# A change to a kernel

A Trainium2 kernel in raw Bass. Each change is traced through the code before it is run; then its result is given, and at the end why.

## The kernel

This version passes the check below. Parts that the changes do not touch are left out, as marked.

~~~python
from contextlib import ExitStack
import concourse.bass as bass
from concourse import mybir
F32 = mybir.dt.float32
I32 = mybir.dt.int32
ALU = mybir.AluOpType
ACT = mybir.ActivationFunctionType
AX_X = mybir.AxisListType.X
P = 128
NB = 32
SK = 77
D = 128
PAIRS = NB // 2
NH = 16
# ... lines 15 to 18 left out
NE1 = 16
SF = 512
# ... lines 21 to 28 stand in the diff
    stats, mv, v, h, y, t = scratch
    for k in range(n):
# ... lines 31 to 50 left out
    for wait in before_write:
        dve.wait_ge(*wait)
# ... lines 53 to 80 stand in the diff
        self.th_ready, self.th_done = sem("th_ready"), sem("th_done")
        self.y_ready, self.y_done = sem("y_ready"), sem("y_done")
def build(nc, a, out, stages="ABCD"):
    with ExitStack() as ctx:
        def sb(name, shape, dt=F32):
            return ctx.enter_context(nc.sbuf_tensor(name, shape, dt))
        def sem(name):
            return ctx.enter_context(nc.semaphore(name))
        ps = ctx.enter_context(nc.psum_tensor("ps", [P, 8, 512], F32))
        x_res = sb("x_res", [P, NB, D])
        ctxT = sb("ctxT", [P, NB * SK])
        ident = sb("ident", [P, P])
# ... lines 93 to 100 left out
        xh = sb("xh", [P, 2, D])
        xhT = sb("xhT", [P, 2 * P])
        qT = sb("qT", [P, C0, 2 * P])
        kbd = sb("kbd", [P, 2, C0, 2 * SK])
        vv = sb("vv", [SK, 2, C0 * P])
        sc = sb("sc", [P, 2, NH * SK])
# ... lines 107 to 111 left out
        xf = sb("xf", [P, 2, D])
        xfT = sb("xfT", [P, P])
# ... lines 114 to 132 stand in the diff
        ne_small = sb("ne_small", [P, 4, NH])
        w1 = sb("w1", [P, 4, D])
# ... lines 135 to 147 left out
        o1T = qT[:, 3, 0:P]
        xs = qT[:, 4, 0:2 * P].rearrange("p (s d) -> p s d", s=2)
# ... lines 150 to 170 stand in the diff
        kz = sem("kbd_zeroed")
        cp_ready = sem("cpair_ready")
# ... lines 173 to 181 left out
        xf_done, xf_stored = sem("xf_done"), [sem("xf_stored0"), sem("xf_stored1")]
        rt_ready, rt_done = sem("rt_ready"), sem("rt_done")
        rl_ready, rl_done = sem("rl_ready"), sem("rl_done")
        out_done = sem("out_done")
        ld_moe0 = sem("ld_moe0")
        ones_set = sem("ones_set")
        order_set = sem("order_set")
# ... lines 189 to 194 stand in the diff
            "xh", "xt", "xt_moved", "q", "q_moved", "k", "k_moved", "k_masked", "v", "v_moved", "v_spread", "s", "masked", "max", "sub",
            "exp", "sum", "rinv", "p", "t", "pt", "ot", "ot_moved", "wo", "wo_part", "x", "xf", "rt", "rt_moved", "rt_kept", "rl",
            "rl_moved", "top", "top_exp", "score", "xs")}
        xs_stored = [sem("xs_stored0"), sem("xs_stored1")]
        sh = {k: sem("sh_" + k) for k in ("gate", "up", "act", "h", "down", "added")}
        y1_loaded, final_done = [sem(f"y1_loaded{g}") for g in range(NB // GROUP)], sem("final_done")
        block = ctx.enter_context(nc.Block())
        @block.sync
        def _(sp):
# ... lines 204 to 223 left out
            sp.dma_start(bv1[:, :], a["bv1"].rearrange("(o n) -> o n", o=1).broadcast_to([SK, D])).then_inc(ld_small, 16)
            sp.dma_start(bo1[:, :], a["bo1"].rearrange("(o n) -> o n", o=1).broadcast_to([P, D])).then_inc(ld_small, 16)
# ... lines 226 to 274 stand in the diff
            def normalise(b, s):
                pool.wait_ge(rinv_done, b + 1)
                p = sc[:, s, :].rearrange("p (h k) -> p h k", h=NH)
                nc.gpsimd.tensor_tensor(p, p, rinv[:, s, :].unsqueeze(2).broadcast_to([P, NH, SK]), ALU.mult).then_inc(p_done, 1)
# ... lines 279 to 281 left out
            with pool.Fori(0, PAIRS - 1) as i:
                pool.wait_ge(v_ready, 4 * i + 4)
                copy_contexts(i + 1)
# ... lines 285 to 323 stand in the diff
                pool.wait_ge(c["k_moved"], i + 1)
                if not (isinstance(b, int) and b < 2):
# ... lines 326 to 337 left out
            def normalise1(b, s):
                pool.wait_ge(c["rinv"], b + 1)
                p = sc[:, s, :].rearrange("p (h k) -> p h k", h=NH)
                nc.gpsimd.tensor_tensor(p, p, rinv[:, s, :].unsqueeze(2).broadcast_to([P, NH, SK]), ALU.mult).then_inc(c["p"], 1)
# ... lines 342 to 347 stand in the diff
            pool.wait_ge(ld_small, 16 * SMALL_LOADS)
# ... lines 349 to 357 stand in the diff
                if not last:
# ... lines 359 to 364 stand in the diff
                keep_xT(b0)
                if not last:
                    mask_keys(b1 + 2, i + 1, 1)
                    normalise1(b0 + 2, 0)
                    spread_values(b1 + 2, 1)
# ... lines 370 to 381 stand in the diff
                act.wait_ge(xt_ready, i + 1)
                nc.scalar.copy(xhT[:, :], ps[:, 5, 0:2 * P]).then_inc(xt_done, 1)
# ... lines 384 to 404 left out
            def body(i, first=False, last=False):
# ... lines 406 to 438 left out
            body(0, first=True)
# ... lines 440 to 486 stand in the diff
                    nc.scalar.copy(dst, src).then_inc(done, 1)
# ... lines 488 to 519 left out
            def body1(i, first=False, last=False):
# ... lines 521 to 561 left out
            body1(0, first=True)
# ... lines 563 to 569 stand in the diff
                    act.wait_ge(sh["gate"], 4 * g + k + 1)
                    if not (isinstance(g, int) and g == 0 and k < 2):
# ... lines 572 to 578 stand in the diff
            def norm_inputs(i):
                free = () if isinstance(i, int) and i == 0 else ((xt_ready, i),)
                rows = [x_res[:, bass.ds(2 * i + s, 1), :].rearrange("p o d -> p (o d)") for s in range(2)]
                layernorm(dve, rows, [xh[:, s, :] for s in range(2)], ln_a, free).then_inc(xh_done, 1)
            def move_k(i):
                for n, (c0, c1, bank) in enumerate(((0, 3, 7), (3, 6, 5), (6, 8, 6))):
                    dve.wait_ge(k_ready, 3 * i + n + 1)
                    m = c1 - c0
                    for half in range(2):
                        lo = 64 * half
                        for s in range(2):
                            src = ps[lo:lo + 64, bank, 0:m * 2 * SK].rearrange("p (c s k) -> p c s k", c=m, s=2)[:, :, s, :]
                            last = nc.vector.tensor_tensor(kbd[lo:lo + 64, s, c0:c1, half * SK:(half + 1) * SK], src,
# ... lines 592 to 625 left out
            def residual_and_norm(i, s):
# ... lines 627 to 629 left out
                dve.wait_ge(wo_ready, b + 1)
# ... lines 631 to 637 stand in the diff
                subtract_max(b1, 1)
                if not last:
                    norm_inputs(i + 1)
                move_oT(b0, 0)
                sums(b1, 1)
                move_oT(b0, 1)
                residual_and_norm(i, 0)
                if not last:
                    move_k(i + 1)
                    move_v(b0 + 2, 0, (7, 5))
                    subtract_max(b0 + 2, 0)
                move_oT(b1, 0)
                if not last:
                    sums(b0 + 2, 0)
                move_oT(b1, 1)
                residual_and_norm(i, 1)
                if not last:
                    move_v(b1 + 2, 1, (5, 6))
# ... lines 656 to 670 left out
            def route(L, logits, first_expert):
                ne, nt, n = L.ne, L.tiles, NB * L.ne
                count = [0]
                def then(ins):
                    count[0] += 1
                    ins.then_inc(L.step, 1)
                    dve.wait_ge(L.step, count[0])
# ... lines 678 to 684 left out
                incl, pos = grid(L.slots + 2), grid(L.slots + 1)
# ... lines 686 to 703 left out
                if L.slots == 2:
# ... lines 705 to 711 left out
                    then(nc.vector.tensor_tensor(e2, z, p2, ALU.add))
                    then(nc.vector.reciprocal(e2, e2))
# ... lines 714 to 720 stand in the diff
                fill, begin, end = (ne_small[:, k, 0:ne] for k in range(3))
                then(nc.vector.tensor_tensor(pos, incl, totals, ALU.subtract))
                then(nc.vector.tensor_scalar(rt_int[:, 0:ne], incl[:, NB - 1, :], (P - 1) / 2, 1.0 / P, ALU.add, ALU.mult))
                then(nc.vector.tensor_copy(fill, rt_int[:, 0:ne]))
                then(nc.vector.tensor_tensor_scan(end, ones[:, 0:ne], fill, 0.0, ALU.mult, ALU.add))
# ... lines 726 to 797 stand in the diff
            nc.vector.tensor_scalar(ne_small[:, 3, :], iota[:, 0:NH], -1.0, float(NE0), ALU.mult, ALU.add).then_inc(order_set, 1)
# ... lines 799 to 805 stand in the diff
                row = x_res[:, bass.ds(b, 1), :].rearrange("p o d -> p (o d)")
                dve.wait_ge(yin_loaded[s], 32 * (i + 1))
                nc.vector.scalar_tensor_tensor(out=row, in0=yin[:, s, 0, :], scalar=topw[:, 0, bass.ds(b, 1)], in1=row,
                                               op0=ALU.mult, op1=ALU.add).then_inc(comb_part, 1)
# ... lines 810 to 814 left out
            def norm_inputs1(i):
# ... lines 816 to 818 left out
                free = () if isinstance(i, int) and i == 0 else ((c["xt"], i),)
                layernorm(dve, [row_of(2 * i + s) for s in range(2)], [xh[:, s, :] for s in range(2)], ln_a, free).then_inc(c["xh"], 1)
            def subtract_max1(b, s):
# ... lines 822 to 825 left out
                for k, n in enumerate((6, 6, 4)):
                    last = nc.vector.tensor_tensor(d[:, 6 * k:6 * k + n, :], ps[:, k, 0:n * SK].rearrange("p (h k) -> p h k", h=n),
# ... lines 828 to 838 left out
            def residual_and_norm1(i, s):
# ... lines 840 to 846 left out
                free = () if isinstance(i, int) and i == 0 else ((c["rt"], b - 1),)
# ... lines 848 to 860 left out
                nc.vector.tensor_scalar(xs[:, s, :], xf[:, s, :], score[:, 3:4], None, ALU.mult).then_inc(c["xs"], 1)
            def body1(i, first=False, last=False):
                b0, b1_ = 2 * i, 2 * i + 1
                subtract_max1(b1_, 1)
                if not last:
                    norm_inputs1(i + 1)
                sums1(b1_, 1)
                if not first:
                    top_logit(b0 - 1)
                    scale_rows(i - 1, 1)
                residual_and_norm1(i, 0)
                if not last:
                    subtract_max1(b0 + 2, 0)
                    sums1(b0 + 2, 0)
                top_logit(b0)
                scale_rows(i, 0)
                residual_and_norm1(i, 1)
                if last:
                    top_logit(b1_)
                    scale_rows(i, 1)
# ... lines 881 to 901 left out
            dve.wait_ge(c["t"], 4 * NB)
# ... lines 903 to 910 stand in the diff
                    dve.wait_ge(sh["act"], 4 * g + k + 1)
                    dve.wait_ge(sh["up"], 4 * g + k + 1)
                    if k == 0 and not (isinstance(g, int) and g == 0):
                        dve.wait_ge(sh["down"], g)
                    nc.vector.tensor_tensor(shared_h[:, k, :], ps[:, 2 * s + 1, :], shared_gate[:, s, :], ALU.mult).then_inc(sh["h"], 1)
                dve.wait_ge(sh["down"], g + 1)
# ... lines 917 to 929 stand in the diff
            def transpose_inputs(i):
# ... lines 931 to 1012 left out
            def body(i, first=False, last=False):
# ... lines 1014 to 1050 left out
            with pe.Fori(1, PAIRS - 1) as i:
                body(i)
            body(PAIRS - 1, last=True)
# ... lines 1054 to 1135 stand in the diff
                pe.wait_ge(c["xh"], i + 1)
# ... lines 1137 to 1196 left out
            def body1(i, first=False, last=False):
# ... lines 1198 to 1233 left out
            body1(0, first=True)
            with pe.Fori(1, PAIRS - 1) as i:
# ... lines 1236 to 1244 stand in the diff
                    s = k % 2
                    if not (isinstance(g, int) and g == 0 and k < 2):
                        pe.wait_ge(sh["h"], 4 * g + k - 1)
                    nc.tensor.matmul(ps[:, 2 * s, :], shg[:, k * P:(k + 1) * P], rows, start=True, stop=True).then_inc(sh["gate"], 1)
                    nc.tensor.matmul(ps[:, 2 * s + 1, :], shu[:, k * P:(k + 1) * P], rows, start=True, stop=True).then_inc(sh["up"], 1)
                pe.wait_ge(sh["h"], 4 * g + 4)
                if not (isinstance(g, int) and g == 0):
                    pe.wait_ge(sh["added"], g)
                for t in range(GROUP):
                    for k in range(4):
# ... lines 1255 to 1271 stand in the diff
    return {
        "x": d["x"], "ctxT": np.ascontiguousarray(d["ctx_1024"].reshape(-1, D).T), "ident": np.eye(P, dtype=np.float32),
# ... lines 1274 to 1298 left out
~~~

## The check

Each version is built for the chip and then run in the instruction-level simulator with its race detector on. The run must end, and the outputs must be finite and agree with the reference within bounds. A version can fail by a data race, a semaphore race, a deadlock, NaN or inf, wrong values, a read of memory that it has not written, or a refusal by the build. The simulator fills memory that was never written with NaN and refuses most reads of bytes that still belong to an earlier tile.

## Change 1, to the kernel above

~~~diff
--- before.py
+++ after.py
@@ -21,8 +21,10 @@
 GROUP = 4
 EPS = 1e-5
 SMALL_LOADS = 11
+TURN = 8
+HALF = TURN // 2
+EARLY = 5
 RSQRT_MAGIC = float(0x5F3759DF)
-BF16 = mybir.dt.bfloat16
 TB = 3
 def layernorm(dve, srcs, dsts, scratch, before_write=()):
     n = len(srcs)
@@ -53,28 +55,27 @@
     for k in range(n):
         last = dve.tensor_scalar(dsts[k], srcs[k], mv[:, k, 0:1], y[:, k:k + 1], ALU.subtract, ALU.mult)
     return last
+def past(j, n):
+    return not isinstance(j, int) or j >= n
 class Experts:
     def __init__(self, nc, ctx, name, ne, slots, width):
         self.ne, self.slots, self.width = ne, slots, width
         self.rows = slots * NB * P
         self.tiles = self.rows // P + ne
-        assert self.tiles % 2 == 0 and self.rows < 2 ** 24
+        assert self.tiles % TURN == 0 and self.tiles * P < 2 ** 24
         def sem(what):
             return ctx.enter_context(nc.semaphore(f"{name}_{what}"))
         def sb(what, shape, dt=F32):
             return ctx.enter_context(nc.sbuf_tensor(f"{name}_{what}", shape, dt))
         self.step = sem("route_step")
-        self.mask_ready, self.rank_ready, self.place_ready = sem("mask_ready"), sem("rank_ready"), sem("place_ready")
-        self.hot_ready, self.hot_used = sem("hot_ready"), sem("hot_used")
-        self.list_ready = sem("list_ready")
-        self.place_col = sb("place_col", [P, slots * NB])
-        self.place_tile = sb("place_tile", [P, slots * NB])
-        self.row_list = sb("row_list", [P, self.tiles], I32)
+        self.mask_ready, self.rank_ready = sem("mask_ready"), sem("rank_ready")
+        self.place_ready, self.tiles_ready = sem("place_ready"), sem("tiles_ready")
+        self.zero_filled, self.rows_placed = sem("zero_filled"), sem("rows_placed")
+        self.place = sb("place", [P, slots * NB], I32)
         self.up_at = sb("up_at", [P, self.tiles], I32)
         self.down_at = sb("down_at", [P, self.tiles], I32)
         self.rows_loaded = [sem(f"rows_loaded{s}") for s in range(2)]
         self.rows_stored = [sem(f"rows_stored{s}") for s in range(2)]
-        self.idx_in, self.idx_out = sem("idx_in"), sem("idx_out")
         self.tx_ready, self.tx_done = sem("tx_ready"), sem("tx_done")
         self.gate_ready, self.up_ready = sem("gate_ready"), sem("up_ready")
         self.act_done, self.h_done = sem("act_done"), sem("h_done")
@@ -114,19 +115,17 @@
         logits0 = sb("logits0", [P, NB, NE0])
         ln_a = (sb("lna_st", [P, 2, 6]), sb("lna_mv", [P, 2, 2]), *(sb(f"lna_{k}", [P, 2]) for k in "vhyt"))
         ln_f = (sb("lnf_st", [P, 1, 6]), sb("lnf_mv", [P, 1, 2]), *(sb(f"lnf_{k}", [P, 1]) for k in "vhyt"))
-        xrows = nc.dram_tensor("xrows", (2 * NB * P, D), F32, kind="Internal").ap()
-        yrows = nc.dram_tensor("yrows", (2 * NB * P, D), F32, kind="Internal").ap()
         L0 = Experts(nc, ctx, "l0", NE0, 2, 512)
+        rows_all = sb("rows_all", [P, NB, D])
+        zeros = sb("zeros", [P, D])
+        xrows = nc.dram_tensor("xrows", (L0.tiles * P, D), F32, kind="Internal").ap()
+        yrows = nc.dram_tensor("yrows", (L0.tiles * P, D), F32, kind="Internal").ap()
         gu0 = sb("gu0", [P, NE0 * 1024])
         dn0 = sb("dn0", [P, NE0 * 512])
-        consts = sb("consts", [P, 2 * P + 2 * 2 * NB])
+        consts = sb("consts", [P, 2 * P])
         iota, tri = consts[:, 0:P], consts[:, P:2 * P]
-        row_parts = consts[:, 2 * P:]
         ones = sb("ones", [P, P])
-        hot_col = sb("hot_col", [P, 2, P], BF16)
-        hot_tile = sb("hot_tile", [P, 2, 2, L0.tiles], BF16)
-        idx_in = sb("idx_in_slot", [P, 2], I32)
-        idx_out = sb("idx_out_slot", [P, 2], I32)
+        pair_place = sb("pair_place", [P, 2, 2], I32)
         topw = sb("topw", [P, 2, NB])
         rt_small = sb("rt_small", [P, 6, 2 * NB])
         rt_int = sb("rt_int", [P, 2 * NB], I32)
@@ -150,21 +149,22 @@
         score = sb("score", [P, 4])
         logits1 = sb("logits1", [P, NB, NE1])
         xT_all = w0[:, :, :].rearrange("p a n -> p (a n)")
-        gu1 = gu0[:, 4096:4096 + NE1 * 2 * D]
+        y1 = gu0[:, 0:NB * D].rearrange("p (b d) -> p b d", d=D)
+        gu1 = gu0[:, NB * D:NB * D + NE1 * 2 * D]
         dn1 = dn0[:, 0:NE1 * D]
         shg, shu, shd = (dn0[:, 2048 + k * SF:2048 + (k + 1) * SF] for k in range(3))
         shared_gate = sb("shared_gate", [P, 2, 512])
         shared_h = qT[:, :, :].rearrange("p c q -> p (c q)").rearrange("p (c n) -> p c n", c=4)
-        xrows1 = nc.dram_tensor("xrows1", (NB * P, D), F32, kind="Internal").ap()
-        yrows1 = nc.dram_tensor("yrows1", (NB * P, D), F32, kind="Internal").ap()
         L1 = Experts(nc, ctx, "l1", NE1, 1, D)
-        xg = xh
+        xrows1 = nc.dram_tensor("xrows1", (L1.tiles * P, D), F32, kind="Internal").ap()
+        yrows1 = nc.dram_tensor("yrows1", (L1.tiles * P, D), F32, kind="Internal").ap()
+        r_scratch = sc[:, :, :].rearrange("p s n -> p (s n)")
+        xg = r_scratch[:, 0:TURN * D].rearrange("p (t d) -> p t d", d=D)
+        ysb = r_scratch[:, TURN * D:2 * TURN * D].rearrange("p (t d) -> p t d", d=D)
         xgT = qT[:, 0:1, :].rearrange("p a (s q) -> p (a s) q", s=2)
         gact = qT[:, 2:6, :].rearrange("p (s a) n -> p s (a n)", s=2)
         hmul = kbd[:, 0, :, :].rearrange("p c n -> p (c n)")[:, 0:1024].rearrange("p (s n) -> p s n", s=2)
         hT = kbd[:, 1, :, :].rearrange("p c n -> p (c n)")[:, 0:1024].rearrange("p (s n) -> p s n", s=2)
-        ysb = xf
-        r_scratch = sc[:, :, :].rearrange("p s n -> p (s n)")
         hold_mask = sb("hold_mask", [P, NB * NH])
         yin = oT[:, 0:4, :].rearrange("p (s k) d -> p s k d", s=2)
         ld = {k: sem("ld_" + k) for k in ("x", "ctx", "id", "wq", "wk", "wv", "wo", "gw")}
@@ -189,6 +189,7 @@
         w_sub, w_exp = sem("w_sub"), sem("w_exp")
         yin_loaded = [sem(f"yin_loaded{s}") for s in range(2)]
         comb_part, comb_done = sem("comb_part"), sem("comb_done")
+        zeros_set, pair_place_ready = sem("zeros_set"), sem("pair_place_ready")
         ld_small, ld_moe1 = sem("ld_small"), sem("ld_moe1")
         mask_step, v1z = sem("mask_step"), sem("v1m_zeroed")
         c = {k: sem("c_" + k) for k in (
@@ -226,49 +227,55 @@
             sp.dma_start(gw1[:, :], a["gw1"]).then_inc(ld_small, 16)
             sp.dma_start(head_rows[:, :], a["head_rows"]).then_inc(ld_small, 16)
             sp.dma_start(mask_in[:, :], a["mask"]).then_inc(ld_small, 16)
+            sp.wait_ge(zeros_set, 1)
+            for L, rows in ((L0, xrows), (L1, xrows1)):
+                sp.dma_start(rows.rearrange("(t p) d -> p t d", p=P),
+                             zeros[:, :].unsqueeze(1).broadcast_to([P, L.tiles, D])).then_inc(L.zero_filled, 16)
             with sp.Fori(0, PAIRS) as i:
                 for s in range(2):
                     sp.wait_ge(xf_done, 2 * i + s + 1)
-                    for slot in range(2):
-                        sp.dma_start(xrows[bass.ds((2 * i + s) * P + slot * NB * P, P), :], xf[:, s, :]).then_inc(xf_stored[s], 16)
-            for s in range(2):
-                sp.wait_ge(L0.rows_stored[s], 16 * L0.tiles // 2)
-            def load_expert_rows(i, s):
-                for k in range(2):
-                    sp.dma_start(yin[:, s, k, :], yrows[bass.ds((2 * i + s) * P + k * NB * P, P), :]).then_inc(yin_loaded[s], 16)
-            def store_scaled_rows(i, s):
-                sp.wait_ge(c["xs"], 2 * i + s + 1)
-                sp.dma_start(xrows1[bass.ds((2 * i + s) * P, P), :], xs[:, s, :]).then_inc(xs_stored[s], 16)
-            for s in range(2):
-                load_expert_rows(0, s)
+                    sp.dma_start(rows_all[:, bass.ds(2 * i + s, 1), :], xf[:, s:s + 1, :]).then_inc(xf_stored[s], 16)
+            def move_tiles(L, xrows, yrows):
+                def tiles_of(rows, g):
+                    return rows[bass.ds(g * HALF * P, HALF * P), :].rearrange("(t p) d -> p t d", p=P)
+                def load(g, h):
+                    sp.dma_start(xg[:, h * HALF:(h + 1) * HALF, :], tiles_of(xrows, g)).then_inc(L.rows_loaded[h], 16)
+                def body(i, last=False):
+                    for h in range(2):
+                        g = 2 * i + h
+                        if not last:
+                            sp.wait_ge(L.tx_ready, HALF * (g + 1))
+                            load(g + 2, h)
+                        sp.wait_ge(L.y_done, HALF * (g + 1))
+                        sp.dma_start(tiles_of(yrows, g), ysb[:, h * HALF:(h + 1) * HALF, :]).then_inc(L.rows_stored[h], 16)
+                sp.wait_ge(L.tiles_ready, 1)
+                sp.wait_ge(L.rows_placed, 16 * L.slots * NB)
+                load(0, 0)
+                load(1, 1)
+                with sp.Fori(0, L.tiles // TURN - 1) as i:
+                    body(i)
+                body(L.tiles // TURN - 1, last=True)
+                for h in range(2):
+                    sp.wait_ge(L.rows_stored[h], 16 * L.tiles // TURN)
+            move_tiles(L0, xrows, yrows)
             sp.dma_start(gu1, a["gu1"]).then_inc(ld_moe1, 16)
             sp.dma_start(dn1, a["dn1"]).then_inc(ld_moe1, 16)
             for weights, name in ((shg, "shg"), (shu, "shu"), (shd, "shd")):
                 sp.dma_start(weights, a[name]).then_inc(ld_moe1, 16)
-            for s in range(2):
-                sp.wait_ge(comb_done, s + 1)
-                load_expert_rows(1, s)
-            with sp.Fori(2, PAIRS) as i:
+            with sp.Fori(0, PAIRS) as i:
                 for s in range(2):
-                    sp.wait_ge(comb_done, 2 * i + s - 1)
-                    load_expert_rows(i, s)
-                for s in range(2):
-                    store_scaled_rows(i - 2, s)
-            for i in (PAIRS - 2, PAIRS - 1):
-                for s in range(2):
-                    store_scaled_rows(i, s)
-            for s in range(2):
-                sp.wait_ge(L1.rows_stored[s], 16 * L1.tiles // 2)
-            y1 = yrows1.rearrange("(b p) d -> p b d", p=P)
+                    sp.wait_ge(c["xs"], 2 * i + s + 1)
+                    sp.dma_start(rows_all[:, bass.ds(2 * i + s, 1), :], xs[:, s:s + 1, :]).then_inc(xs_stored[s], 16)
+            move_tiles(L1, xrows1, yrows1)
             for g in range(NB // GROUP):
-                sp.dma_start(gu0[:, g * GROUP * D:(g + 1) * GROUP * D].rearrange("p (b d) -> p b d", d=D),
-                             y1[:, g * GROUP:(g + 1) * GROUP, :]).then_inc(y1_loaded[g], 16)
-            sp.wait_ge(final_done, NB // GROUP)
-            sp.dma_start(out.rearrange("b s d -> s b d"), x_res[:, :, :]).then_inc(out_done, 16)
-            sp.wait_ge(out_done, 16)
+                sp.wait_ge(final_done, g + 1)
+                sp.dma_start(out[g * GROUP:(g + 1) * GROUP].rearrange("b s d -> s b d"),
+                             x_res[:, g * GROUP:(g + 1) * GROUP, :]).then_inc(out_done, 16)
+            sp.wait_ge(out_done, 16 * NB // GROUP)
         @block.gpsimd
         def _(pool):
             nc.gpsimd.memset(kbd[:, :, :, :], 0.0).then_inc(kz, 1)
+            nc.gpsimd.memset(zeros[:, :], 0.0).then_inc(zeros_set, 1)
             nc.gpsimd.memset(ones[:, :], 1.0).then_inc(ones_set, 1)
             def copy_contexts(i):
                 nc.gpsimd.tensor_copy(cpair[:, :], ctxT[:, bass.ds(i * 2 * SK, 2 * SK)]).then_inc(cp_ready, 1)
@@ -285,39 +292,15 @@
                 normalise(2 * i + 1, 1)
                 normalise(2 * i + 2, 0)
             normalise(NB - 1, 1)
-            def move_rows(L, xrows, yrows):
-                def fetch(i, s):
-                    j = 2 * i + s
-                    nc.gpsimd.tensor_copy(idx_in[:, s:s + 1], L.row_list[:, bass.ds(j, 1)]).then_inc(L.idx_in, 1)
-                    pool.wait_ge(L.idx_in, j + 1)
-                    nc.gpsimd.indirect_dma_start(xg[:, s, :], None, xrows[0:L.rows, :], bass.IndirectOffsetOnAxis(idx_in[:, s:s + 1], 0),
-                                                 bounds_check=bound, oob_is_err=False).then_inc(L.rows_loaded[s], 16)
-                def store(i, s):
-                    j = 2 * i + s
-                    nc.gpsimd.tensor_copy(idx_out[:, s:s + 1], L.row_list[:, bass.ds(j, 1)]).then_inc(L.idx_out, 1)
-                    pool.wait_ge(L.idx_out, j + 1)
-                    pool.wait_ge(L.y_done, j + 1)
-                    nc.gpsimd.indirect_dma_start(yrows[0:L.rows, :], bass.IndirectOffsetOnAxis(idx_out[:, s:s + 1], 0), ysb[:, s, :], None,
-                                                 bounds_check=bound, oob_is_err=False).then_inc(L.rows_stored[s], 16)
-                def body(i, first=False, last=False):
-                    for s in range(2):
-                        if not last:
-                            pool.wait_ge(L.tx_ready, 2 * i + s + 1)
-                            fetch(i + 1, s)
-                        if not first:
-                            pool.wait_ge(L.rows_stored[s], 16 * i)
-                        store(i, s)
-                pool.wait_ge(L.list_ready, 1)
-                bound = pool.to_reg(L.rows - 1)
-                fetch(0, 0)
-                fetch(0, 1)
-                body(0, first=True)
-                with pool.Fori(1, L.tiles // 2 - 1) as i:
-                    body(i)
-                body(L.tiles // 2 - 1, last=True)
-            for s in range(2):
-                pool.wait_ge(xf_stored[s], 32 * PAIRS)
-            move_rows(L0, xrows, yrows)
+            def place_rows(L, stored, xrows):
+                for s in range(2):
+                    pool.wait_ge(stored[s], 16 * PAIRS)
+                pool.wait_ge(L.zero_filled, 16)
+                pool.wait_ge(L.place_ready, 1)
+                for n in range(L.slots * NB):
+                    nc.gpsimd.indirect_dma_start(xrows, bass.IndirectOffsetOnAxis(L.place[:, n:n + 1], 0), rows_all[:, n % NB, :],
+                                                 None).then_inc(L.rows_placed, 16)
+            place_rows(L0, xf_stored, xrows)
             def copy_contexts1(i):
                 nc.gpsimd.tensor_copy(cpair[:, :], ctxT[:, bass.ds(i * 2 * SK, 2 * SK)]).then_inc(cp_ready, 1)
             def mask_keys(b, i, s):
@@ -342,6 +325,22 @@
             def keep_xT(b):
                 pool.wait_ge(c["rt_moved"], b + 1)
                 nc.gpsimd.tensor_copy(xT_all[:, bass.ds(b * P, P)], xfT[:, :]).then_inc(c["rt_kept"], 1)
+            def fetch_results(i, s):
+                if not (isinstance(i, int) and i == 0):
+                    pool.wait_ge(comb_done, 2 * i + s - 1)
+                copied = 2 * i + s + 1 if isinstance(i, int) else pool.to_reg(2 * i + s + 1)
+                nc.gpsimd.tensor_copy(pair_place[:, s, :].unsqueeze(1),
+                                      L0.place[:, :].rearrange("p (k b) -> p b k", k=2)[:, bass.ds(2 * i + s, 1), :]
+                                      ).then_inc(pair_place_ready, 1)
+                pool.wait_ge(L0.rows_stored[0], 16 * L0.tiles // TURN)
+                pool.wait_ge(pair_place_ready, copied)
+                for k in range(2):
+                    nc.gpsimd.indirect_dma_start(yin[:, s, k, :], None, yrows,
+                                                 bass.IndirectOffsetOnAxis(pair_place[:, s, k:k + 1], 0)).then_inc(yin_loaded[s], 16)
+            for h in range(2):
+                pool.wait_ge(L0.rows_stored[h], 16 * L0.tiles // TURN)
+            fetch_results(0, 0)
+            fetch_results(0, 1)
             nc.gpsimd.memset(v1m[:, :, :, :], 0.0).then_inc(v1z, 1)
             pool.wait_ge(v1z, 1)
             copy_contexts1(0)
@@ -349,9 +348,11 @@
             mask_keys(0, 0, 0)
             spread_values(0, 0)
             mask_keys(1, 0, 1)
+            fetch_results(1, 0)
+            fetch_results(1, 1)
             normalise1(0, 0)
             spread_values(1, 1)
-            def body1(i, first=False, last=False):
+            def body1(i, first=False, last=False, fetch=True):
                 b0, b1 = 2 * i, 2 * i + 1
                 if not first:
                     keep_xT(b0 - 1)
@@ -359,6 +360,9 @@
                     pool.wait_ge(c["v"], 2 * i + 2)
                     copy_contexts1(i + 1)
                 normalise1(b1, 1)
+                if fetch:
+                    fetch_results(i + 2, 0)
+                    fetch_results(i + 2, 1)
                 if not last:
                     mask_keys(b0 + 2, i + 1, 0)
                     spread_values(b0 + 2, 0)
@@ -370,12 +374,16 @@
                 else:
                     keep_xT(b1)
             body1(0, first=True)
-            with pool.Fori(1, PAIRS - 1) as i:
+            with pool.Fori(1, PAIRS - 2) as i:
                 body1(i)
-            body1(PAIRS - 1, last=True)
-            for s in range(2):
-                pool.wait_ge(xs_stored[s], 16 * PAIRS)
-            move_rows(L1, xrows1, yrows1)
+            body1(PAIRS - 2, fetch=False)
+            body1(PAIRS - 1, last=True, fetch=False)
+            place_rows(L1, xs_stored, xrows1)
+            for h in range(2):
+                pool.wait_ge(L1.rows_stored[h], 16 * L1.tiles // TURN)
+            for b in range(NB):
+                nc.gpsimd.indirect_dma_start(y1[:, b, :], None, yrows1, bass.IndirectOffsetOnAxis(L1.place[:, b:b + 1], 0)
+                                             ).then_inc(y1_loaded[b // GROUP], 16)
         @block.scalar
         def _(act):
             def move_xT(i):
@@ -440,47 +448,42 @@
             with act.Fori(1, PAIRS - 1) as i:
                 body(i)
             body(PAIRS - 1, last=True)
-            def experts(L, func, up_bank):
+            def experts(L, func):
                 def move_xT(j, s):
                     act.wait_ge(L.tx_ready, j + 1)
+                    if past(j, 2):
+                        act.wait_ge(L.up_ready, j - 1)
                     nc.scalar.copy(xgT[:, s, :], ps[:, 4, 0:P]).then_inc(L.tx_done, 1)
                 def gate(j, s):
                     act.wait_ge(L.gate_ready, j + 1)
+                    if past(j, 2):
+                        act.wait_ge(L.h_done, j - 1)
                     nc.scalar.activation(gact[:, s, 0:L.width], ps[:, 2 * s, 0:L.width], func).then_inc(L.act_done, 1)
-                def move_y(i, s, first=False):
-                    j = 2 * i + s
+                def move_y(j, t, i):
                     act.wait_ge(L.y_ready, j + 1)
-                    if not first:
-                        act.wait_ge(L.rows_stored[s], 16 * i)
-                    nc.scalar.copy(ysb[:, s, :], ps[:, 7, 0:D]).then_inc(L.y_done, 1)
-                def body(i, first=False, second=False, last=False):
-                    j = 2 * i
-                    if not first:
-                        act.wait_ge(L.up_ready, j)
-                    move_xT(j + 1, 1)
-                    if not first:
-                        act.wait_ge(L.h_done, j - 1)
-                    gate(j, 0)
-                    if not first:
-                        move_y(i - 1, 1, first=second)
-                    if not last:
-                        act.wait_ge(L.up_ready, j + 1)
-                        move_xT(j + 2, 0)
-                    if not first:
-                        act.wait_ge(L.h_done, j)
-                    gate(j + 1, 1)
-                    move_y(i, 0, first=first)
+                    if t % HALF == 0 and past(j, TURN):
+                        act.wait_ge(L.rows_stored[t // HALF], 16 * i)
+                    nc.scalar.copy(ysb[:, t, :], ps[:, 7, 0:D]).then_inc(L.y_done, 1)
+                def body(i, first=False, last=False):
+                    for t in range(TURN):
+                        j = TURN * i + t
+                        if not (last and t == TURN - 1):
+                            move_xT(j + 1, (t + 1) % 2)
+                        gate(j, t % 2)
+                        if t:
+                            move_y(j - 1, t - 1, i)
+                        elif not first:
+                            move_y(j - 1, TURN - 1, i - 1)
                 move_xT(0, 0)
                 body(0, first=True)
-                body(1, second=True)
-                with act.Fori(2, L.tiles // 2 - 1) as i:
+                with act.Fori(1, L.tiles // TURN - 1) as i:
                     body(i)
-                body(L.tiles // 2 - 1, last=True)
-                move_y(L.tiles // 2 - 1, 1)
+                body(L.tiles // TURN - 1, last=True)
+                move_y(L.tiles - 1, TURN - 1, L.tiles // TURN - 1)
             act.wait_ge(w_sub, 1)
             nc.scalar.activation(rt_small[:, 3, 0:NB], rt_small[:, 3, 0:NB], ACT.Exp)
             nc.scalar.activation(r_scratch[:, 512:512 + NB * NE0], r_scratch[:, 512:512 + NB * NE0], ACT.Exp).then_inc(w_exp, 1)
-            experts(L0, ACT.Gelu, None)
+            experts(L0, ACT.Gelu)
             def move1(ready, count, dst, src, done, bias=None):
                 act.wait_ge(ready, count)
                 if bias is None:
@@ -563,7 +566,6 @@
             with act.Fori(1, PAIRS - 1) as i:
                 body1(i)
             body1(PAIRS - 1, last=True)
-            experts(L1, ACT.Silu, None)
             def shared(g):
                 for k in range(4):
                     s = k % 2
@@ -572,7 +574,11 @@
                         act.wait_ge(sh["h"], 4 * g + k - 1)
                     nc.scalar.activation(shared_gate[:, s, :], ps[:, 2 * s, :], ACT.Silu).then_inc(sh["act"], 1)
             shared(0)
-            with act.Fori(1, NB // GROUP) as g:
+            with act.Fori(1, EARLY) as g:
+                shared(g)
+            act.wait_ge(sh["down"], EARLY)
+            experts(L1, ACT.Silu)
+            with act.Fori(EARLY, NB // GROUP) as g:
                 shared(g)
         @block.vector
         def _(dve):
@@ -631,7 +637,7 @@
                 dve.wait_ge(wo_part, b + 1)
                 nc.vector.tensor_tensor(row, ps[:, 7, 0:D], row, ALU.add).then_inc(wo_done, 1)
                 dve.drain()
-                free = () if isinstance(i, int) and i == 0 else ((xf_stored[s], 32 * i), (rt_ready, b - 1))
+                free = () if isinstance(i, int) and i == 0 else ((xf_stored[s], 16 * i), (rt_ready, b - 1))
                 layernorm(dve, [row], [xf[:, s, :]], ln_f, free).then_inc(xf_done, 1)
             def body(i, last=False):
                 b0, b1 = 2 * i, 2 * i + 1
@@ -714,7 +720,7 @@
                     then(nc.vector.tensor_tensor(topw[:, 0, :], z, e2, ALU.mult))
                     then(nc.vector.tensor_tensor(topw[:, 1, :], p2, e2, ALU.mult))
                 dve.wait_ge(L.rank_ready, 2)
-                totals = ps[:, 1, 0:n].rearrange("p (b e) -> p b e", e=ne)
+                totals = ps[:, 7, 0:n].rearrange("p (b e) -> p b e", e=ne)
                 for e in range(ne):
                     last = nc.vector.tensor_tensor_scan(incl[:, :, e], ones[:, 0:NB], totals[:, :, e], 0.0, ALU.mult, ALU.add)
                 then(last)
@@ -726,72 +732,43 @@
                 then(nc.vector.tensor_tensor(begin, end, fill, ALU.subtract))
                 then(nc.vector.tensor_scalar(begin, begin, float(P), None, ALU.mult))
                 then(nc.vector.tensor_tensor(pos, pos, over_b(begin), ALU.add))
-                then(nc.vector.tensor_tensor(pos, pos, ps[:, 0, 0:n].rearrange("p (b e) -> p b e", e=ne), ALU.add))
+                then(nc.vector.tensor_tensor(pos, pos, ps[:, 6, 0:n].rearrange("p (b e) -> p b e", e=ne), ALU.add))
                 m = L.slots * NB
                 at = rt_small[:, 4, 0:m]
                 for k in range(L.slots):
                     then(nc.vector.tensor_tensor(eq, masks[k], pos, ALU.mult))
                     then(nc.vector.tensor_reduce(at[:, k * NB:(k + 1) * NB], eq, AX_X, ALU.add))
-                then(nc.vector.tensor_scalar(rt_int[:, 0:m], at, -(P - 1) / 2, 1.0 / P, ALU.add, ALU.mult))
-                then(nc.vector.tensor_copy(L.place_tile[:, 0:m], rt_int[:, 0:m]))
-                then(nc.vector.scalar_tensor_tensor(out=L.place_col[:, 0:m], in0=L.place_tile[:, 0:m], scalar=-float(P), in1=at,
-                                                    op0=ALU.mult, op1=ALU.add))
+                then(nc.vector.tensor_copy(L.place[:, 0:m], at))
+                nc.vector.tensor_copy(ne_small[:, 0, 0:1], at[:, 0:1]).then_inc(L.place_ready, 1)
                 past = r_scratch[:, 0:nt * ne].rearrange("p (j e) -> p j e", e=ne)
                 then(nc.vector.tensor_tensor(past, iota[:, 0:nt].unsqueeze(2).broadcast_to([P, nt, ne]),
                                              end.unsqueeze(1).broadcast_to([P, nt, ne]), ALU.is_ge))
                 expert = r_scratch[:, 1024:1024 + nt]
                 then(nc.vector.tensor_reduce(expert, past, AX_X, ALU.add))
                 then(nc.vector.tensor_scalar(L.up_at[:, :], expert, float(ne - 1), float(2 * L.width), ALU.min, ALU.mult))
-                nc.vector.tensor_scalar(L.down_at[:, :], expert, float(ne - 1), float(L.width), ALU.min, ALU.mult).then_inc(L.place_ready, 1)
-            def one_hot(L):
-                dve.wait_ge(L.place_ready, 1)
-                def hot(i, s):
-                    n = 2 * i + s
-                    nc.vector.tensor_scalar(hot_col[:, s, :], iota, L.place_col[:, bass.ds(n, 1)], None, ALU.is_equal)
-                    nc.vector.scalar_tensor_tensor(out=hot_tile[:, s, :, 0:L.tiles],
-                                                   in0=iota[:, 0:L.tiles].unsqueeze(1).broadcast_to([P, 2, L.tiles]),
-                                                   scalar=L.place_tile[:, bass.ds(n, 1)],
-                                                   in1=row_parts[:, bass.ds(2 * n, 2)].unsqueeze(2).broadcast_to([P, 2, L.tiles]),
-                                                   op0=ALU.is_equal, op1=ALU.mult).then_inc(L.hot_ready, 1)
-                hot(0, 0)
-                hot(0, 1)
-                with dve.Fori(1, L.slots * NB // 2) as i:
-                    for s in range(2):
-                        dve.wait_ge(L.hot_used, 2 * i + s - 1)
-                        hot(i, s)
-                dve.wait_ge(L.hot_used, L.slots * NB)
-                t = r_scratch[:, 0:L.tiles]
-                nc.vector.tensor_scalar(t, ps[:, 2, 0:L.tiles], 64.0, -1.0, ALU.mult, ALU.add).then_inc(L.place_ready, 1)
-                dve.wait_ge(L.place_ready, 2)
-                nc.vector.tensor_tensor(L.row_list[:, :], t, ps[:, 2, L.tiles:2 * L.tiles], ALU.add).then_inc(L.list_ready, 1)
+                nc.vector.tensor_scalar(L.down_at[:, :], expert, float(ne - 1), float(L.width), ALU.min, ALU.mult).then_inc(L.tiles_ready, 1)
             def experts(L):
                 def multiply(j, s):
                     dve.wait_ge(L.act_done, j + 1)
                     dve.wait_ge(L.up_ready, j + 1)
+                    if past(j, 2):
+                        dve.wait_ge(L.th_ready, j - 1)
                     nc.vector.tensor_tensor(hmul[:, s, 0:L.width], ps[:, 2 * s + 1, 0:L.width], gact[:, s, 0:L.width], ALU.mult).then_inc(L.h_done, 1)
                 def move_hT(j, s):
                     dve.wait_ge(L.th_ready, j + 1)
+                    if past(j, 2):
+                        dve.wait_ge(L.y_ready, j - 1)
                     nc.vector.tensor_copy(hT[:, s, 0:L.width], ps[:, 5 + s, 0:L.width]).then_inc(L.th_done, 1)
-                def body(i, first=False, second=False):
-                    j = 2 * i
-                    if not first:
-                        if not second:
-                            dve.wait_ge(L.y_ready, j - 2)
-                        move_hT(j - 1, 1)
-                        dve.wait_ge(L.th_ready, j - 1)
-                    multiply(j, 0)
-                    if not first:
-                        dve.wait_ge(L.y_ready, j - 1)
-                    move_hT(j, 0)
-                    if not first:
-                        dve.wait_ge(L.th_ready, j)
-                    multiply(j + 1, 1)
+                def body(i, first=False):
+                    for t in range(TURN):
+                        j = TURN * i + t
+                        if not (first and t == 0):
+                            move_hT(j - 1, (t - 1) % 2)
+                        multiply(j, t % 2)
                 body(0, first=True)
-                body(1, second=True)
-                with dve.Fori(2, L.tiles // 2) as i:
+                with dve.Fori(1, L.tiles // TURN) as i:
                     body(i)
-                dve.wait_ge(L.y_ready, L.tiles - 2)
-                move_hT(L.tiles - 1, 1)
+                move_hT(L.tiles - 1, (L.tiles - 1) % 2)
             dve.wait_ge(rl_done, NB)
             dve.wait_ge(ld_small, 16 * SMALL_LOADS)
             dve.wait_ge(ones_set, 1)
@@ -799,7 +776,6 @@
             dve.wait_ge(order_set, 1)
             dve.wait_ge(t_ready, 4 * NB)
             route(L0, logits0[:, :, :], ne_small[:, 3, 0:NE0])
-            one_hot(L0)
             experts(L0)
             def combine(i, s):
                 b = 2 * i + s
@@ -903,8 +879,6 @@
             nc.vector.tensor_scalar(ne_small[:, 3, :], iota[:, 0:NH], -1.0, float(NE1), ALU.mult, ALU.add).then_inc(order_set, 1)
             dve.wait_ge(order_set, 2)
             route(L1, logits1[:, :, :], ne_small[:, 3, 0:NE1])
-            one_hot(L1)
-            experts(L1)
             def shared(g):
                 for k in range(4):
                     s = k % 2
@@ -917,13 +891,16 @@
                 rows = x_res[:, bass.ds(GROUP * g, GROUP), :]
                 nc.vector.tensor_tensor(rows, ps[:, 4, :].rearrange("p (b d) -> p b d", d=D), rows, ALU.add).then_inc(sh["added"], 1)
             shared(0)
-            with dve.Fori(1, NB // GROUP) as g:
+            with dve.Fori(1, EARLY) as g:
+                shared(g)
+            experts(L1)
+            with dve.Fori(EARLY, NB // GROUP) as g:
                 shared(g)
             for g in range(NB // GROUP):
-                dve.wait_ge(y1_loaded[g], 16)
+                dve.wait_ge(y1_loaded[g], 16 * GROUP)
                 dve.wait_ge(sh["added"], g + 1)
                 rows = x_res[:, g * GROUP:(g + 1) * GROUP, :]
-                nc.vector.tensor_tensor(rows, rows, gu0[:, g * GROUP * D:(g + 1) * GROUP * D].rearrange("p (b d) -> p b d", d=D),
+                nc.vector.tensor_tensor(rows, rows, y1[:, g * GROUP:(g + 1) * GROUP, :],
                                         ALU.add).then_inc(final_done, 1)
         @block.tensor
         def _(pe):
@@ -1054,82 +1031,62 @@
             def ranks(L):
                 pe.wait_ge(L.mask_ready, 1)
                 n = NB * L.ne
-                nc.tensor.matmul(ps[:, 0, 0:n], tri, hold_mask[:, 0:n], start=True, stop=True).then_inc(L.rank_ready, 1)
-                nc.tensor.matmul(ps[:, 1, 0:n], ones[:, :], hold_mask[:, 0:n], start=True, stop=True).then_inc(L.rank_ready, 1)
-            def row_numbers(L):
-                last_n = L.slots * NB - 1
-                def add(i, s):
-                    n = 2 * i + s
-                    pe.wait_ge(L.hot_ready, n + 1)
-                    const = isinstance(n, int)
-                    nc.tensor.matmul(ps[:, 2, 0:2 * L.tiles], hot_col[:, s, :],
-                                     hot_tile[:, s, :, :].rearrange("p a j -> p (a j)")[:, 0:2 * L.tiles] if L.tiles == hot_tile.shape[3]
-                                     else hot_tile[:, s, :, 0:L.tiles],
-                                     start=const and n == 0, stop=const and n == last_n).then_inc(L.hot_used, 1)
-                add(0, 0)
-                add(0, 1)
-                with pe.Fori(1, L.slots * NB // 2 - 1) as i:
-                    add(i, 0)
-                    add(i, 1)
-                add(L.slots * NB // 2 - 1, 0)
-                add(L.slots * NB // 2 - 1, 1)
+                nc.tensor.matmul(ps[:, 6, 0:n], tri, hold_mask[:, 0:n], start=True, stop=True).then_inc(L.rank_ready, 1)
+                nc.tensor.matmul(ps[:, 7, 0:n], ones[:, :], hold_mask[:, 0:n], start=True, stop=True).then_inc(L.rank_ready, 1)
             def experts(L, up_w, down_w):
                 w, chunks = L.width, L.width // P
-                def turn_rows(i, s):
-                    pe.wait_ge(L.rows_loaded[s], 16 * (i + 1))
-                    nc.tensor.transpose(ps[:, 4, 0:P], xg[:, s, :], ident[:, :]).then_inc(L.tx_ready, 1)
-                def gate_or_up(j, s, half, ready):
-                    at = pe.value_load(L.up_at[0:1, bass.ds(j, 1)], min_val=0, max_val=(L.ne - 1) * 2 * w)
-                    nc.tensor.matmul(ps[:, 2 * s + half, 0:w], xgT[:, s, :], up_w[:, bass.ds(at + half * w, w)],
-                                     start=True, stop=True).then_inc(ready, 1)
+                def turn_rows(j, t, i):
+                    if past(j, 1):
+                        pe.wait_ge(L.tx_done, j)
+                    if t % HALF == 0:
+                        pe.wait_ge(L.rows_loaded[t // HALF], 16 * (i + 1))
+                    nc.tensor.transpose(ps[:, 4, 0:P], xg[:, t, :], ident[:, :]).then_inc(L.tx_ready, 1)
                 def turn_hidden(j, s):
                     pe.wait_ge(L.h_done, j + 1)
+                    if past(j, 2):
+                        pe.wait_ge(L.th_done, j - 1)
                     for c in range(chunks):
                         mm = nc.tensor.transpose(ps[:, 5 + s, c * P:(c + 1) * P], hmul[:, s, c * P:(c + 1) * P], ident[:, :])
                     mm.then_inc(L.th_ready, 1)
                 def down(j, s):
                     at = pe.value_load(L.down_at[0:1, bass.ds(j, 1)], min_val=0, max_val=(L.ne - 1) * w)
                     pe.wait_ge(L.th_done, j + 1)
+                    if past(j, 1):
+                        pe.wait_ge(L.y_done, j)
                     for c in range(chunks):
                         mm = nc.tensor.matmul(ps[:, 7, 0:D], hT[:, s, c * P:(c + 1) * P], down_w[:, bass.ds(at + c * D, D)],
                                               start=c == 0, stop=c == chunks - 1)
                     mm.then_inc(L.y_ready, 1)
-                def tile(i, s, first=False, second=False, last=False):
-                    j = 2 * i + s
-                    if not last:
+                def body(i, first=False, last=False):
+                    for t in range(TURN):
+                        j, s = TURN * i + t, t % 2
+                        if t < TURN - 1:
+                            turn_rows(j + 1, t + 1, i)
+                        elif not last:
+                            turn_rows(j + 1, 0, i + 1)
+                        at = pe.value_load(L.up_at[0:1, bass.ds(j, 1)], min_val=0, max_val=(L.ne - 1) * 2 * w)
                         pe.wait_ge(L.tx_done, j + 1)
-                        turn_rows(i + s, 1 - s)
-                    else:
-                        pe.wait_ge(L.tx_done, j + 1)
-                    if not (first or second):
-                        pe.wait_ge(L.h_done, j - 1)
-                    gate_or_up(j, s, 0, L.gate_ready)
-                    if not first:
-                        if not (second or isinstance(j, int) and j < 4):
-                            pe.wait_ge(L.th_done, j - 2)
-                        turn_hidden(j - 1, 1 - s)
-                    gate_or_up(j, s, 1, L.up_ready)
-                    if not first:
-                        if not second:
-                            pe.wait_ge(L.y_done, j - 1)
-                        down(j - 1, 1 - s)
-                turn_rows(0, 0)
-                tile(0, 0, first=True)
-                tile(0, 1, second=True)
-                tile(1, 0)
-                tile(1, 1)
-                with pe.Fori(2, L.tiles // 2 - 1) as i:
-                    tile(i, 0)
-                    tile(i, 1)
-                tile(L.tiles // 2 - 1, 0)
-                tile(L.tiles // 2 - 1, 1, last=True)
+                        if past(j, 2):
+                            pe.wait_ge(L.h_done, j - 1)
+                        nc.tensor.matmul(ps[:, 2 * s, 0:w], xgT[:, s, :], up_w[:, bass.ds(at, w)],
+                                         start=True, stop=True).then_inc(L.gate_ready, 1)
+                        if not (first and t == 0):
+                            turn_hidden(j - 1, 1 - s)
+                        nc.tensor.matmul(ps[:, 2 * s + 1, 0:w], xgT[:, s, :], up_w[:, bass.ds(at + w, w)],
+                                         start=True, stop=True).then_inc(L.up_ready, 1)
+                        if not (first and t == 0):
+                            down(j - 1, 1 - s)
+                pe.wait_ge(L.tiles_ready, 1)
+                turn_rows(0, 0, 0)
+                body(0, first=True)
+                with pe.Fori(1, L.tiles // TURN - 1) as i:
+                    body(i)
+                body(L.tiles // TURN - 1, last=True)
                 turn_hidden(L.tiles - 1, 1)
-                pe.wait_ge(L.y_done, L.tiles - 1)
                 down(L.tiles - 1, 1)
             pe.wait_ge(ld_small, 16 * SMALL_LOADS)
             pe.wait_ge(ones_set, 1)
             ranks(L0)
-            row_numbers(L0)
             pe.wait_ge(ld_moe0, 32)
             experts(L0, gu0, dn0)
             def transpose_inputs1(i):
@@ -1236,9 +1193,7 @@
                 body1(i)
             body1(PAIRS - 1, last=True)
             ranks(L1)
-            row_numbers(L1)
             pe.wait_ge(ld_moe1, 16 * 5)
-            experts(L1, gu1, dn1)
             def shared(g):
                 rows = xT_all[:, bass.ds(g * GROUP * P, GROUP * P)]
                 for k in range(4):
@@ -1255,17 +1210,21 @@
                         mm = nc.tensor.matmul(ps[:, 4, t * D:(t + 1) * D], shared_h[:, k, t * P:(t + 1) * P], shd[:, k * D:(k + 1) * D],
                                               start=k == 0, stop=k == 3)
                 mm.then_inc(sh["down"], 1)
-            pe.wait_ge(L1.h_done, L1.tiles)
             pe.wait_ge(c["rt_kept"], NB)
             shared(0)
-            with pe.Fori(1, NB // GROUP) as g:
+            with pe.Fori(1, EARLY) as g:
+                shared(g)
+            pe.wait_ge(sh["added"], EARLY)
+            experts(L1, gu1, dn1)
+            pe.wait_ge(L1.tx_done, L1.tiles)
+            pe.wait_ge(L1.h_done, L1.tiles)
+            with pe.Fori(EARLY, NB // GROUP) as g:
                 shared(g)
 def lay_out(inputs):
     import numpy as np
     d = {k: np.asarray(v) for k, v in inputs.items()}
     iota = np.broadcast_to(np.arange(P, dtype=np.float32), (P, P))
-    number = 1 + np.arange(P)[:, None] + P * np.arange(2 * NB)[None, :]
-    consts = np.concatenate([iota, np.triu(np.ones((P, P), np.float32), 1), np.stack([number // 64, number % 64], 2).reshape(P, -1)], 1).astype(np.float32)
+    consts = np.concatenate([iota, np.triu(np.ones((P, P), np.float32), 1)], 1)
     turned = lambda w: np.ascontiguousarray(np.asarray(w).T)
     up = np.asarray(d["L0_ffn_gate_up_w"])
     down = np.asarray(d["L0_ffn_down_w"])
~~~

### Trace

1. Hunks in order.
- Constants: `TURN = 8`, `HALF = 4`, `EARLY = 5`; `BF16` goes; `past(j, n)` is new.
- `Experts`: `place` (I32) replaces the one-hot columns and `row_list`; new semaphores `tiles_ready`, `zero_filled`, `rows_placed`.
- Buffers: `rows_all`, `zeros`, `pair_place` are added; `xrows`/`yrows` are padded to `tiles * P`; `xg` and `ysb` move into `sc`; `y1` is `gu0[:, 0:4096]`.
- SP: zero fill, `xf` and `xs` copied to `rows_all`, dense `move_tiles`, output stored by group.
- Pool: `place_rows` scatter, `fetch_results` gather, final gather to `y1`.
- ACT, DVE and PE experts: turns of 8 tiles. Rank banks go from 0/1 to 6/7.
- L1: shared groups 0 to 4 run before `experts(L1)`, groups 5 to 7 after.
- `lay_out`: `consts` shrinks to 2P columns, matching the tile.

2. Shapes. The value of NE0 is not printed. With 8, L0 has 64+8 = 72 tiles, and L1 has 32+16 = 48; both divide by 8. `sc` holds 2·16·77 = 2464 columns, and `xg` plus `ysb` take 2048. `gu1` ends at 4096+4096 = 8192 = NE0·1024. `rows_all` adds 16 KiB and the removals return about 2 KiB; the total cannot be formed from the printed lines.

3. Scatter. `then(nc.vector.tensor_copy(L.place[:, 0:m], at))` completes before the `ne_small` copy increments `place_ready`. That copy overwrites `fill`, whose last reader was the subtraction producing `begin`; `end` is another row. Pool waits 16·16 on each `xf_stored[s]`, with one DMA per row tile now, so 16 stores per parity match. `zero_filled` is waited too. SP waits 16·64 on `rows_placed`, the full total, so no partial count is used. Can scatters in flight together be called a race on `xrows`? Destination rows are distinct by rank, and the earlier kernel also let `store(i, 0)` and `store(i, 1)` fly together into `yrows`. Padding rows are zeros, written before the scatter.

4. Loads and stores of tiles. Load g+2 waits `tx_ready` 4(g+1): for g=0 tiles 0..3 are turned. PE waits `rows_loaded[h]` 16(i+1); tile 8 waits 32 on half 0. Store g waits `y_done` 4(g+1). ACT before tile 8 waits `rows_stored[0]` 16, and before tile 12 `rows_stored[1]` 16. Last: 9 stores per half, 144 = 16·72/8; L1: 6 stores, 96. Each semaphore has one DMA in flight.

5. Expert pipeline at tile j. PE: transpose j+1 after `tx_done` j+1, gate j after `h_done` j-1, hidden transpose j-1 after `h_done` j and `th_done` j-2, up j, down j-1 after `th_done` j and `y_done` j-1. ACT: xT j+1 (`up_ready` j), gate j, y j-1. DVE: hT j-1, multiply j. Does a cycle arise? Multiply j-1 needs up j-1 and gate j-1, both earlier; down j-1 needs hT j-1, which DVE reaches before multiply j. At tile 0 the j-1 parts are skipped on all three engines. No cycle, and each slot of `xgT`, `gact`, `hmul`, `hT` has its release wait.

6. The name `past`: `route` assigns a local `past`, but it never calls the function; the expert closures resolve to the module name. No clash.

7. `sc` between phases. In L0, `expert` at column 1024 is read by `down_at`, which raises `tiles_ready`; SP loads `xg` only after it, and PE (hence `ysb`) too. Layer 1 writes `sc` from DVE while stores of `ysb` could be open? Pool waits both `rows_stored` before `fetch_results(0, 0)`, and `combine` waits `yin_loaded`. The printed lines do not place `combine(0)` before the first `subtract_max1`; the norm of layer 1 needs the combined row, so that order is the natural one.

8. `fetch_results(i, s)`: `comb_done` 2i+s-1 means pair i-1 of that parity is combined, and the DVE had waited for both DMAs. That frees `pair_place[:, s]` and `yin`. In pool `body1(i)` the fetch of i+2 needs the combine of i+1, which DVE does before `sums1(b1_, 1)`. For i=13 it fetches 15; the two peeled bodies fetch none. No deadlock.

9. Ranks in banks 6/7. Route reads them on DVE; L1 early shared groups use banks 0 to 4 only, and experts wait `tiles_ready` before using 6 and 7. Same-bank collision does not occur there.

10. Shared groups moved ahead of experts. `shared_h` is the whole of `qT`, flat columns 0..2047. Experts put `xgT` and `gact` in `qT`: ACT waits `sh["down"]` 5 first, so those writes follow the PE reads. Afterwards PE waits `tx_done` and `h_done` at 48, and DVE has passed `up_ready` 48. That side closes.

11. Another tenant of `qT` is `xs = qT[:, 4, 0:2 * P]`, flat 1024..1279, inside `shared_h[:, 2, :]` (1024..1535). SP reads it with `sp.dma_start(rows_all[...], xs[:, s:s + 1, :]).then_inc(xs_stored[s], 16)`. Rows 30 and 31 are the last. Who orders DVE's k=2 write of `shared(0)` after those two reads?
- Before, experts(L1) came first, and their start hung on pool's `pool.wait_ge(xs_stored[s], 16 * PAIRS)`.
- Now DVE goes from `route(L1, ...)` straight to `shared(0)`. It waits `sh["act"]` 3 and `sh["up"]` 3. PE's up k=2 waits `sh["h"]` 1, `rt_kept` 32 and `ld_moe1` 80. Pool raises the last `rt_kept` before `place_rows(L1, ...)` waits `xs_stored`. The weight loads were issued before the `xs` copies. `route` waits `step`, `rank_ready` and mask work only.
- `rows_placed`, `zero_filled` and `rows_loaded` of L1 are not on DVE's path before `shared(0)`.

12. Could slot reuse waits cover it? A wait in `scale_rows` before writing pair i could cover only copies of pair i-1; the final pair has no later writer there. Lines 881 to 901 are left out, and a final `xs_stored` wait could stand there, though the earlier order gave no need for one. The Trainium skill's architecture overview says engines synchronise only through semaphores and that unsynchronised access to the same memory is a real hazard; the route's length is no ordering.

13. The final part: four gathers per group give 64 = `16 * GROUP`; `final_done` g+1 gates each output store; `out_done` total is 128. These close.

14. Weighing: the counts and the pipeline hold. The one open pair is SP's last `xs` reads against DVE's write of `shared_h[:, 2, :]` in `shared(0)`, exposed by moving the shared groups ahead of the experts. The forecast is a data race, with doubt left by the omitted lines and the SBUF total.

Verdict before the run: it fails with a data race (chance of passing: 32 in 100).

### Result

The version failed with a data race.

~~~text
RaceCondition: Single-core race (core 0)
WRITE(qT) without proper synchronization with prior op READ(qT) that updates xs_stored0 to 256, but this WRITE only waited on xs_stored0 >= 240. The prior op is SDMA packets on HWDGE queue of SP (qSPDynamicHW) engines 0,1,2,3,4,5,6,7,8,9,10,11,12,13,14,15 (#130 on engine 0).
Prior Instruction I-196 :  SP DMACopy out=[dt.float32@rows_all_set:R[SP_tmp_194][[4096, 128], [1, 128]]] in=[dt.float32@qT_set+1024:[[2048, 128], [1, 128]]] queue=qSPDynamicHW mode=Copy oob_is_err=True cce_op=AluOpType.bypass single_packet=False ant_dge_precooked=False  update:S[xs_stored0]+=16
Current Instruction I-3291 : DVE TensorTensor wait:S[sh_up]>=3 out=[dt.float32@qT_set+1024:[[2048, 128], [1, 512]]] in=[dt.float32@ps_set+512:[[4096, 128], [1, 512]], dt.float32@shared_gate_set:[[1024, 128], [1, 512]]] op=AluOpType.mult  update:S[sh_h]++1
~~~

## Trying a fix

Step 11 found this pair. I-196 is SP's copy of `xs`, slot 0, raising `xs_stored0` to 256; I-3291 is DVE's k=2 product into `shared_h`, after `sh_up` 3. DVE had only 240 behind it. Slot 1 lies in the same write, so both final counts are needed.

~~~diff
--- before.py
+++ after.py
@@ -880,4 +880,6 @@
             dve.wait_ge(order_set, 2)
             route(L1, logits1[:, :, :], ne_small[:, 3, 0:NE1])
+            for s in range(2):
+                dve.wait_ge(xs_stored[s], 16 * PAIRS)
             def shared(g):
                 for k in range(4):
~~~

Each `xs_stored[s]` takes 16 copies, so 256 is the full total and both final reads precede `shared(0)`. SP's copies need only `c["xs"]`, which DVE raises before `route(L1, ...)`, so the wait cannot close a cycle. No space is added. The remaining risk is a later fault in `experts(L1)`, the final gathers or the output, which the first run did not reach; their printed counts hold. Chance of passing: 82 in 100.

The patched version passed the check.

The run confirms that the added waits close the reported pair in the simulator, and that no later fault stops the check; the patched version was not run on a chip. The patch cures the fault and keeps the change. DVE's k=0 and k=1 products no longer overlap the last `xs` copies; a wait just before k=2 of `shared(0)` would serve too. The forecast's "SP's copies need only `c["xs"]`" is false: SP first passes the waits of `move_tiles(L0, xrows, yrows)`. Those waits end with layer 0's tile stores, and Pool waits for these stores before it fetches any result for layer 1, so the added wait still closes no cycle. The forecast's "both final counts are needed" is stricter than the rule: within one ring a later packet's write comes after an earlier packet's read, and slot 1's last copy follows slot 0's on SP's queue with the same shape. Where both use the same 16 rings, the full count of slot 1 also shows that slot 0's reads are finished (not run).

## Why change 1 failed

The rule comes from the Trainium skill's architecture overview: engines are ordered through semaphores, and unsynchronised access to the same memory is a real hazard. For a DMA, the full count on its semaphore shows that its reads are finished.

Before the change, `experts(L1)` stood in front of `shared(0)` and needed rows that Pool fetched after `pool.wait_ge(xs_stored[s], 16 * PAIRS)`, so the chain covered the last copies. The change put `shared(0)` ahead of those experts, and no wait on its new path took over.

A chip could store hidden values in `rows_all` in place of scaled rows, since no wait puts the last reads of `xs` before DVE's write (not run).

The trace in hindsight. The verdict was right, and step 11 decided it. Step 12's guess that a reuse wait covers only the previous pair matches the reported 240, though the line with that wait is left out. Its doubt about a final `xs_stored` wait in lines 881 to 901 is settled by the message for slot 0: none covered 256. For slot 1 the same follows from the code, but the message does not name it.

Steps 4 and 13 hold on a recount: 144 and 96 for the tile stores, 64 for each group's gathers and 128 for the output.

Step 2 assumed NE0 = 8. Steps 7 and 8 place `combine` through left-out lines. The passing patched version supports the scatter of step 3 and the pipeline of step 5 in the simulator only.

To carry over. When a phase is moved ahead of another, list every alias of the buffers it writes and check that the last access to each alias, by a DMA or by any engine, the writing one included, is ordered before the write on the new path, for example by a wait or a chain of waits. An intermediate count of a DMA's semaphore does not show that its reads are finished. A slot-reuse wait inside the earlier loop leaves the final trip uncovered.
